# A change to a kernel

A Trainium2 kernel in Tile. Each change is traced through the code before it is run; then its result is given, and at the end why.

## The kernel

This version passes the check below. Parts that the changes do not touch are left out, as marked.

~~~python
import math
from contextlib import ExitStack
import concourse.bass as bass
import concourse.tile as tile
from concourse import mybir
from concourse.bass import ds
from concourse._compat import with_exitstack
F32 = mybir.dt.float32
BF = mybir.dt.bfloat16
I32 = mybir.dt.int32
AF = mybir.ActivationFunctionType
OP = mybir.AluOpType
AX = mybir.AxisListType
# ... lines 14 to 23 stand in the diff
@with_exitstack
def gnn_kernel(ctx: ExitStack, tc: tile.TileContext, x, src, dst, ea, Ws, Wes, a_srcs, a_dsts, a_edges,
               biases, mid_ws, theta_w, phi_w, fc1_w, bn0_g, bn0_b, bn1_g, bn1_b, out, E):
    nc = tc.nc
    N, D = x.shape
    L = Ws.shape[0]
    ED = Wes.shape[1]
    MID = mid_ws.shape[0]
    CE = src.shape[1]
    EP = P * CE
    NB = -(-N // P)
# ... lines 35 to 47 stand in the diff
    nc.gpsimd.iota(iota, pattern=[[1, P]], base=0, channel_multiplier=0, allow_small_or_imprecise_dtypes=True)
    pcol = const.tile([P, 1], F32, name="pcol")
    nc.gpsimd.iota(pcol, pattern=[[0, 1]], base=0, channel_multiplier=1, allow_small_or_imprecise_dtypes=True)
    ident = const.tile([P, P], F32, name="ident")
    nc.vector.tensor_scalar(ident, iota, pcol, None, op0=OP.is_equal)
    onesq = const.tile([P, P], F32, name="onesq")
    nc.vector.memset(onesq, 1.0)
    onec = onesq[:, 0:1]
# ... lines 56 to 58 left out
    nc.vector.tensor_copy(iotab, iota)
    identb = const.tile([P, P], BF, name="identb")
    nc.vector.tensor_copy(identb, ident)
# ... lines 62 to 76 stand in the diff
    neq_d = dram.tile([Q // GQ, P, GQ, P], BF, name="neq_d")
    eqt_d = dram.tile([Q // GQ, P, GQ, P], BF, name="eqt_d")
    table = dram.tile([NT, HW], F32, name="table")
# ... lines 80 to 82 left out
    e0_d = dram.tile([C // G, P, G * P], F32, name="e0_d")
# ... lines 84 to 90 left out
        nc.sync.dma_start(t, bass.AP(tensor=vec.tensor, offset=vec.offset, ap=[[1, vec.shape[-1]], [1, 1]]))
    def regs(row, q0, n, engine, top):
# ... lines 93 to 98 stand in the diff
        return a[:, :, None].to_broadcast([P, n, w])
    def norm_relu(h, xt, pool):
# ... lines 101 to 106 left out
        nc.scalar.activation(m, m, AF.Sqrt, bias=epsc, scale=1.0 / D)
# ... lines 108 to 110 left out
    def to_features(hT, h, psum):
        for t in range(0, NB, 4):
            n = min(4, NB - t)
            ps = psum.tile([P, 4, P], F32, name="tf")
# ... lines 115 to 117 left out
    with tc.tile_pool(name="gat", bufs=1) as gp:
# ... lines 119 to 121 left out
        adE = gp.tile([P, Q], F32, name="adE")
        t0E = gp.tile([P, Q], F32, name="t0E")
        ael = gp.tile([P, C], F32, name="ael")
# ... lines 125 to 151 stand in the diff
            if TAIL:
                nc.vector.memset(xt[:, NF, :], 0.0)
# ... lines 154 to 164 stand in the diff
            nc.sync.dma_start(dsti, dst)
            srcu = sp.tile([P, CE], I32, name="srcu")
# ... lines 167 to 178 left out
            VB = sp.tile([P, 8 * L], F32, name="VB")
            nc.vector.memset(VB, 0.0)
            for k in range(8):
# ... lines 182 to 194 stand in the diff
            nc.vector.tensor_tensor(dstf, dstf, fill, OP.add)
            EC = 64
            for c in range(0, CE, EC):
# ... lines 198 to 200 left out
                ps = pp.tile([P, EC * L], F32, name="aep", bufs=2)
# ... lines 202 to 223 left out
            def halves(v, lo, hi):
                t = sp.tile([P, CE], I32, name="hti")
                nc.vector.tensor_single_scalar(t, v, P - 1, op=OP.bitwise_and)
                nc.vector.tensor_copy(lo, t)
                nc.vector.tensor_single_scalar(t, v, 7, op=OP.arith_shift_right)
                nc.vector.tensor_copy(hi, t)
# ... lines 230 to 235 stand in the diff
            nxf = sp.tile([P, 1], F32, name="nxf")
            nc.vector.memset(nxf, BIG)
# ... lines 238 to 244 left out
            up = pp.tile([P, 512], F32, name="bp", bufs=2)
# ... lines 246 to 250 left out
            with tc.If(unsorted > 0):
                key, slot = dstf, fill
                mask = sp.tile([P, CE], I32, name="mask")
                before = sp.tile([P, P], F32, name="before")
# ... lines 255 to 270 left out
                    tq = pp.tile([P, 512], F32, name="bp", bufs=2)
# ... lines 272 to 294 left out
                for c in range(0, CE, EC):
                    n = min(EC, CE - c)
                    rc = sw.tile([P, EC, R], F32, name="rec", bufs=3)
                    nc.sync.dma_start(rc[:, :n], old[:, c:c + n, :])
                    records(rc[:, :n, :], c, n)
# ... lines 300 to 307 stand in the diff
            nc.tensor.matmul(cp[:, 0, :], upto, nv, start=True, stop=True)
# ... lines 309 to 318 stand in the diff
            nc.vector.tensor_copy(tl, ni)
            be = sp.tile([P, 3, NB], F32, name="be")
            nc.vector.tensor_tensor_scan(be[:, 0, :], onesq[:, :NB], tl, 0.0, OP.mult, OP.add)
# ... lines 322 to 325 left out
            nc.vector.scalar_tensor_tensor(be[:, 2, :], be[:, 1, :], float(-K * P), be[:, 2, :], op0=OP.mult, op1=OP.add)
            bt = sp.tile([NB, 3, P], F32, name="bt")
            tp = pp.tile([P, 512], F32, name="bp", bufs=2)
# ... lines 329 to 334 stand in the diff
            tb = sp.tile([P, Q], F32, name="tb")
            for c in range(0, Q, 512):
                n = min(512, Q - c)
                tp = pp.tile([P, 512], F32, name="bp", bufs=2)
# ... lines 339 to 344 left out
            for r, w in enumerate((HW, L, P, 3 * P)):
                nc.vector.tensor_scalar(tbi[32 * r:32 * r + 1], tb[32 * r:32 * r + 1], float(w), None, op0=OP.mult)
            nc.vector.tensor_scalar(tb128, tb, float(P), None, op0=OP.mult)
            nc.gpsimd.iota(posb, pattern=[[K * P, Q]], base=0, channel_multiplier=K, allow_small_or_imprecise_dtypes=True)
# ... lines 349 to 355 stand in the diff
                n = min(512, Q - c)
                tp = pp.tile([P, 512], F32, name="bp", bufs=2)
                nc.tensor.matmul(tp[:, :n], bt[:, 2, :], tboh[:, c:c + n], start=True, stop=True)
                nc.vector.tensor_tensor(posb[:, c:c + n], posb[:, c:c + n], tp[:, :n], OP.add)
# ... lines 360 to 438 stand in the diff
            nc.vector.tensor_tensor(aeloop, ael5, last_bc(rd, NB, L), OP.mult)
        def heads(l, lp, pp):
            w = lp.tile([P, HW], F32, name="w")
            nc.sync.dma_start(w[:, :D], Ws[l])
            for k, a in ((D, a_dsts), (D + 1, a_srcs)):
# ... lines 444 to 446 left out
                nc.vector.scalar_tensor_tensor(wj, w[:, :D], 1.0, ab, op0=OP.mult, op1=OP.mult,
                                               accum_out=w[:, k:k + 1])
            for t in range(0, NB, 3):
                n = min(3, NB - t)
                ps = pp.tile([P, 3, HW], F32, name="hp")
# ... lines 452 to 455 left out
            nc.vector.tensor_copy(nod[:, 1, :], hb[:, :, D + 1])
            nc.vector.memset(hb[:, :, D:D + 1], 1.0)
# ... lines 458 to 464 stand in the diff
                for k, to in ((0, adE), (1, t0E)):
                    tp = pp.tile([NB, P], F32, name="ntp")
                    nc.tensor.transpose(tp, nod[:, k, :], ident)
                    nT = lp.tile([NB, P], F32, name="nT", bufs=2)
                    nc.scalar.copy(nT, tp)
                    for c in range(0, Q, 512):
                        n = min(512, Q - c)
                        ps = pp.tile([P, 512], F32, name="ep")
                        nc.tensor.matmul(ps[:, :n], nT, tboh[:, c:c + n], start=True, stop=True)
                        nc.scalar.copy(to[:, c:c + n], ps[:, :n])
                rem = lp.tile([P, Q], F32, name="rem")
# ... lines 476 to 508 stand in the diff
                    nc.vector.tensor_tensor_scan(TS[:, q0 + 1:q0 + 1 + GQ], rst, tm, TS[:, q0:q0 + 1], OP.add, OP.max)
                    u = ep.tile([P, 2, GQ], F32, name="u")
                    nc.vector.tensor_tensor(u[:, 0, :], TS[:, sl], rst, OP.add)
# ... lines 512 to 516 left out
                    cor = ep.tile([P, GQ], F32, name="cor")
                    nc.vector.tensor_tensor(cor, m[:, 0, :], m[:, 1, :], OP.subtract)
# ... lines 519 to 527 stand in the diff
                    nc.vector.tensor_tensor(v, t, last_bc(am[:, :, 0], GQ, K), OP.add)
                    nc.vector.scalar_tensor_tensor(v, v, SLOPE_ATT, v, op0=OP.mult, op1=OP.max)
                    nc.vector.tensor_tensor(v, v, last_bc(am[:, :, 1], GQ, K), OP.subtract)
                    ex = ep.tile([P, GQ, K], F32, name="ex")
                    nc.scalar.activation(ex, v, AF.Exp)
# ... lines 533 to 552 stand in the diff
            bb = lp.tile([P, D], F32, name="bb")
            bc_row(bb, biases[l])
            nc.vector.tensor_tensor(cn, hb[:, :, :D], last_bc(rd, NB, D), OP.mult)
            nc.vector.tensor_tensor(cn, cn, mid_bc(bb, NB, D), OP.add)
        with tc.tile_pool(name="row", bufs=1) as sp, tc.tile_pool(name="roww", bufs=3) as sw, \
                tc.tile_pool(name="rowp", bufs=1, space=PSUM) as pp:
            rows(sp, sw, pp)
            with tc.tile_pool(name="ln1", bufs=1) as lp, tc.tile_pool(name="ln1p", bufs=1, space=PSUM) as p1:
# ... lines 561 to 563 left out
        with tc.tile_pool(name="fo", bufs=1) as lp, tc.tile_pool(name="fp", bufs=2, space=PSUM) as pp:
# ... lines 565 to 568 left out
        for i in range(MID):
            attention(i + 1)
            with tc.tile_pool(name="mid", bufs=1) as lp, tc.tile_pool(name="midw", bufs=2) as lw, \
                    tc.tile_pool(name="midp", bufs=2, space=PSUM) as pp:
# ... lines 573 to 590 left out
                    py = pp.tile([P, 4 * P], F32, name="py")
# ... lines 592 to 597 left out
        with tc.tile_pool(name="res", bufs=1) as lp:
# ... lines 599 to 606 left out
    with tc.tile_pool(name="ec", bufs=1) as gp:
        A = gp.tile([P, NB, D], F32, name="A")
        Af = A.rearrange("p b d -> p (b d)")
        h2 = gp.tile([P, NB, D], F32, name="h2")
        A3 = gp.tile([P, NB, 3, D], BF, name="A3")
        A3f = A3.rearrange("p b k d -> p (b k d)")
# ... lines 613 to 618 left out
        S0, SC0, S1, PAD, MU1, V1, SC1, SH1, T0, T1 = (sc[:, k:k + 1] for k in range(10))
        with tc.tile_pool(name="ecn", bufs=1) as lp, tc.tile_pool(name="ecp", bufs=2, space=PSUM) as pp:
# ... lines 621 to 649 left out
            nc.vector.tensor_tensor(Bt, A, A3[:, :, 0, :], OP.subtract)
            nc.vector.tensor_copy(A3[:, :, 1, :], Bt)
# ... lines 652 to 684 stand in the diff
            nc.vector.reciprocal(T0, T0)
            nc.vector.tensor_tensor(to, T0, gamma, OP.mult)
        scale_of(SC0, S0, bn[:, 0:1])
        npad = float(C * P - E)
        with tc.tile_pool(name="p2", bufs=3) as ep, tc.tile_pool(name="p2p", bufs=4, space=PSUM) as pp:
            nc.vector.tensor_scalar(T1, bn[:, 1:2], 0.0, None, op0=OP.max)
            ps = pp.tile([P, 1], F32, name="padp", bufs=1)
            nc.tensor.matmul(ps, fT, T1, start=True, stop=True)
# ... lines 693 to 699 stand in the diff
                for q in range(G // 4):
                    ps = pp.tile([P, 512], F32, name="eps")
# ... lines 702 to 707 stand in the diff
            nc.vector.tensor_scalar(MU1, MU1, 1.0 / E, None, op0=OP.mult)
            nc.vector.tensor_scalar(T1, MU1, -1.0, None, op0=OP.mult)
# ... lines 710 to 721 left out
            nc.vector.tensor_tensor(SH1, SC1, T1, OP.mult)
            nc.vector.tensor_tensor(SH1, SH1, bn[:, 3:4], OP.add)
# ... lines 724 to 739 stand in the diff
                nc.sync.dma_start(neq, neq_d[i])
# ... lines 741 to 768 stand in the diff
            nc.sync.dma_start(out[:NF * P, :].rearrange("(t q) d -> q t d", q=P), A[:, :NF, :])
            if TAIL:
# ... lines 771 to 774 left out
def kernel(**inputs):
# ... lines 776 to 792 left out
    for name in _INS:
        arrays[f"in_{name}_dram"] = a[name]
        args.append(nc.dram_tensor(f"in_{name}_dram", a[name].shape, _mybir.dt.from_np(a[name].dtype),
                                   kind="ExternalInput").ap())
    args.append(nc.dram_tensor("out_0_dram", a['x'].shape, _mybir.dt.float32, kind="ExternalOutput").ap())
# ... lines 798 to 801 left out
~~~

## The check

Each version is built for the chip and then run in the instruction-level simulator with its race detector on. The run must end, and the outputs must be finite and agree with the reference within bounds. A version can fail by a data race, a semaphore race, a deadlock, NaN or inf, wrong values, a read of memory that it has not written, or a refusal by the build. The simulator fills memory that was never written with NaN and refuses most reads of bytes that still belong to an earlier tile. Tile gives a tile its slot at its first write; tiles of one tag take their slots in the order in which the code first writes them, while other ready work may be reordered; a deadlock over slots is found when the kernel is built. The race detector takes semaphore waits and drains, with what follows from them, as order. Queue order serves between TensorE's matmuls and transposes, except in the row-tile case below; on another engine it does not order a compute instruction's write after an earlier compute instruction's read, whatever the distance. It also counts as data races, when nothing orders them, two engines on one PSUM bank and 32-partition quadrant, reads included; two matmuls from different row tiles of one tiling mode into one bank and quadrant; and two Pool instructions in which different Q7 cores both read or both write the same 16 partitions, the cores being counted from each operand's start partition. A wait on an engine's compute instruction covers its earlier compute instructions. Most reads of SBUF or PSUM bytes last written under another tensor's name are refused, padding included.

## Change 1, to the kernel above

~~~diff
--- before.py
+++ after.py
@@ -14,10 +14,12 @@
 PSUM = bass.MemoryType.PSUM
 DVE = mybir.EngineType.DVE
 ACT = mybir.EngineType.Activation
+PE = mybir.EngineType.PE
 P = 128
-K = 2
+K = 4
 G = 16
 GQ = G // K
+RQ = 16
 R = 8
 BIG = 1.0e30
 ALPHA, THETA, SLOPE_ATT, SLOPE_MID, EPS = 0.2, 0.2, 0.2, 0.01, 1e-5
@@ -35,13 +37,14 @@
     NF, TAIL = N // P, N % P
     Q = ((E + (K - 1) * N) // K + (P - 1) * NB) // P
     Q = -(-Q // GQ) * GQ
+    QM = min(Q, GQ * -(-((2 * E + (K - 1) * N) // (2 * K * P) + NB // 2 + 1) // GQ))
     C = K * Q
     NP = NB * P
     HW = D + 2
     ZROW = NP
     NT = 2 * NP + 1
-    S = (EP + 4) * R
-    assert L == 5 and D == P and K == 2 and ED * 8 == P and CE >= P
+    S = (EP + 2 * K) * R
+    assert L == 5 and D == P and K == 4 and ED * 8 == P and CE >= P
     const = ctx.enter_context(tc.tile_pool(name="const", bufs=1))
     dram = ctx.enter_context(tc.tile_pool(name="dram", bufs=1, space=bass.MemoryType.DRAM))
     iota = const.tile([P, P], F32, name="iota")
@@ -62,15 +65,16 @@
     epsc = const.tile([P, 1], F32, name="epsc")
     nc.vector.memset(epsc, EPS)
     srci = const.tile([P, C], I32, name="srci")
-    va = const.tile([P, C], F32, name="va")
     dl = const.tile([P, Q], F32, name="dl")
     reset = const.tile([P, Q], F32, name="reset")
     tboh = const.tile([NB, Q], F32, name="tboh")
     tbi = const.tile([97, Q], I32, name="tbi")
     deg = const.tile([P, NB], F32, name="deg")
+    padn = const.tile([P, NB], F32, name="padn")
+    more = const.tile([1, 1], I32, name="more")
     outdeg = const.tile([P, NB], F32, name="outdeg")
     aeloop = const.tile([P, NB, L], F32, name="aeloop")
-    rec_d = dram.tile([2 * S // (K * R), K * R], F32, name="rec_d")
+    rec_d = dram.tile([S // R, K * R], F32, name="rec_d")
     lin = [dram.tile([EP, R], F32, name=f"lin{k}") for k in range(2)]
     vd = dram.tile([ED, L], F32, name="vd")
     ae_d = dram.tile([L, P, C], F32, name="ae_d")
@@ -93,6 +97,16 @@
         _, r = nc.values_load_multi_w_load_instructions(
             tbi[32 * row:32 * row + 1, ds(q0, n)], engines=[engine], min_val=0, max_val=top, skip_runtime_bounds_check_because="tile buckets are below NB")
         return r
+    def over(step, do, before=None):
+        for q0 in range(0, QM, step):
+            do(q0, min(step, QM - q0))
+        if QM < Q:
+            n = nc.values_load_multi_w_load_instructions(more, min_val=0, max_val=Q, skip_runtime_bounds_check_because="a count of blocks")[1][0]
+            with tc.If(n > 0):
+                if before:
+                    before()
+                for q0 in range(QM, Q, step):
+                    do(q0, min(step, Q - q0))
     def mid_bc(a, n, w):
         return a[:, None, :].to_broadcast([P, n, w])
     def last_bc(a, n, w):
@@ -125,27 +139,26 @@
         TS = gp.tile([P, Q + 1], F32, name="TS")
         nod = gp.tile([P, 2, NB], F32, name="nod")
         R6 = gp.tile([P, Q, 6], BF, name="R6")
-        oneb = gp.tile([P, 1], BF, name="oneb")
-        nc.vector.memset(oneb, 1.0)
         zr = gp.tile([P, HW], F32, name="zr")
         nc.vector.memset(zr, 0.0)
         nc.scalar.dma_start(table[ZROW:ZROW + 1, :], zr[:1])
         nc.scalar.dma_start(btable[ZROW:ZROW + 1, :], zr[:1, :D])
         nc.scalar.dma_start(table[NP + 1:, :].rearrange("(t q) w -> q t w", q=P), mid_bc(zr, NB, HW))
-        slo, shi = (R6.rearrange("p q k -> p (q k)")[:, k * CE:(k + 1) * CE] for k in range(2))
-        posb, vos, tb128 = adE, t0E, TS[:, 1:]
-        def count(to, lo, hi, sw, pp):
+        slo = gp.tile([P, CE], BF, name="slo")
+        shi = gp.tile([P, CE], BF, name="shi")
+        posb, vos, tb128, padq = adE, t0E, TS[:, 1:], R6[:, :, 0]
+        def count(to, lo, hi, sw, pp, c0=0, c1=CE):
             po = pp.tile([P, NB], F32, name="po", bufs=1)
-            for c in range(0, CE, G):
-                n = min(G, CE - c)
+            for c in range(c0, c1, G):
+                n = min(G, c1 - c)
                 ol = sw.tile([P, G, P], BF, name="ol", bufs=2)
                 nc.vector.tensor_tensor(ol[:, :n], mid_bc(iotab, n, P), last_bc(lo[:, c:c + n], n, P), OP.is_equal)
                 oo = sw.tile([P, G, NB], BF, name="oo", bufs=2)
                 nc.vector.tensor_tensor(oo[:, :n], mid_bc(iotab[:, :NB], n, NB), last_bc(hi[:, c:c + n], n, NB), OP.is_equal)
                 for j in range(n):
-                    nc.tensor.matmul(po, ol[:, j, :], oo[:, j, :], start=(c + j == 0), stop=(c + j == CE - 1))
+                    nc.tensor.matmul(po, ol[:, j, :], oo[:, j, :], start=(c + j == c0), stop=(c + j == c1 - 1))
                 yield
-            nc.vector.tensor_copy(to, po)
+            nc.vector.tensor_tensor(to, to, po, OP.add)
         def first(lp, pp):
             xt = hbf[:, :NB * D].rearrange("p (b d) -> p b d", d=D)
             hn = lp.tile([P, NB, D], F32, name="hn")
@@ -154,11 +167,12 @@
             rows_in(xt, x)
             norm_relu(hn, xt, lp)
             to_features(xT, hn, pp)
-        def three(to, v, tmp):
-            nc.vector.tensor_copy(to[:, :, 0], v)
-            nc.vector.tensor_tensor(tmp, v, to[:, :, 0], OP.subtract)
-            nc.vector.tensor_copy(to[:, :, 1], tmp)
-            nc.vector.tensor_tensor(to[:, :, 2], tmp, to[:, :, 1], OP.subtract)
+        def three(to, v, tmp=None):
+            tmp = v if tmp is None else tmp
+            nc.vector.tensor_copy(to[..., 0], v)
+            nc.vector.tensor_tensor(tmp, v, to[..., 0], OP.subtract)
+            nc.vector.tensor_copy(to[..., 1], tmp)
+            nc.vector.tensor_tensor(to[..., 2], tmp, to[..., 1], OP.subtract)
         with tc.tile_pool(name="sort", bufs=1) as sp, tc.tile_pool(name="sortw", bufs=2) as sw, \
                 tc.tile_pool(name="sortp", bufs=1, space=PSUM) as pp:
             dsti = sp.tile([P, CE], I32, name="dsti")
@@ -182,13 +196,16 @@
                 nc.sync.dma_start(VB[ED * k:ED * (k + 1), L * k:L * (k + 1)], vd)
             rf = rec_d.rearrange("a b -> (a b)")
             def records(t, c, n):
-                for o, q in ((0, nc.sync), (S - R, nc.scalar)):
-                    q.dma_start(rf[o:o + EP * R].rearrange("(p w) -> p w", p=P)[:, c * R:(c + n) * R], t.rearrange("p c r -> p (c r)"))
-            tailp = sp.tile([1, 5, R], F32, name="tailp")
+                for k in range(K):
+                    o = k * (S - R)
+                    (nc.scalar if k % 2 else nc.sync).dma_start(rf[o:o + EP * R].rearrange("(p w) -> p w", p=P)[:, c * R:(c + n) * R], t.rearrange("p c r -> p (c r)"))
+            tailp = sp.tile([1, 3 * K, R], F32, name="tailp")
             nc.vector.memset(tailp, 0.0)
             nc.vector.memset(tailp[:, :, 0:2], float(NP))
-            for o, n in ((0, 3), (S - R, 5)):
-                nc.sync.dma_start(rf[o + EP * R:o + (EP + n) * R].rearrange("(a w) -> a w", a=1), tailp[:, :n].rearrange("a c r -> a (c r)"))
+            for k in range(K):
+                o = k * (S - R) + EP * R
+                n = ((k + 1) * (S - R) if k < K - 1 else K * S) - o
+                nc.sync.dma_start(rf[o:o + n].rearrange("(a w) -> a w", a=1), tailp[:, :n // R].rearrange("a c r -> a (c r)"))
             fill, dstf, cum = (xT[:, k * CE:(k + 1) * CE] for k in range(3))
             nc.vector.tensor_copy(dstf, dsti)
             nc.vector.tensor_scalar(fill, dstf, 0.0, float(NP + 1), op0=OP.is_lt, op1=OP.mult)
@@ -230,6 +247,8 @@
             dlo = sp.tile([P, CE], BF, name="dlo")
             dhi = sp.tile([P, CE], BF, name="dhi")
             halves(dsti, dlo, dhi)
+            nc.vector.memset(deg, 0.0)
+            nc.vector.memset(outdeg, 0.0)
             for _ in count(deg, dlo, dhi, sw, pp):
                 pass
             halves(srcu, slo, shi)
@@ -300,8 +319,9 @@
             ni = sp.tile([P, NB], I32, name="ni")
             nv = sp.tile([P, NB], F32, name="nv")
             nc.vector.tensor_scalar(ni, deg, float(K - 1), None, op0=OP.add)
-            nc.vector.tensor_single_scalar(ni, ni, 1, op=OP.arith_shift_right)
+            nc.vector.tensor_single_scalar(ni, ni, K.bit_length() - 1, op=OP.arith_shift_right)
             nc.vector.tensor_copy(nv, ni)
+            nc.vector.scalar_tensor_tensor(padn, nv, float(K), deg, op0=OP.mult, op1=OP.subtract)
             upto = sp.tile([P, P], F32, name="upto")
             nc.vector.tensor_scalar(upto, iota, pcol, None, op0=OP.is_ge)
             cp = pp.tile([P, 3, NB], F32, name="cp")
@@ -309,10 +329,7 @@
             nc.tensor.matmul(cp[:, 1, :], onesq, nv, start=True, stop=True)
             nc.tensor.matmul(cp[:, 2, :], onesq, deg, start=True, stop=True)
             vo = sp.tile([P, NB], F32, name="vo")
-            nc.vector.tensor_copy(ni, deg)
-            nc.vector.tensor_single_scalar(ni, ni, 1, op=OP.bitwise_and)
-            nc.vector.tensor_scalar(vo, ni, -1.0e6, 1.0e6, op0=OP.mult, op1=OP.add)
-            nc.vector.tensor_tensor(vo, vo, cp[:, 0, :], OP.add)
+            nc.vector.tensor_copy(vo, cp[:, 0, :])
             tl = sp.tile([P, NB], F32, name="tl")
             nc.vector.tensor_scalar(ni, cp[:, 1, :], float(P - 1), None, op0=OP.add)
             nc.vector.tensor_single_scalar(ni, ni, 7, op=OP.arith_shift_right)
@@ -329,6 +346,7 @@
             for k in range(3):
                 nc.tensor.transpose(tp[:NB, k * P:(k + 1) * P], be[:, k, :], ident)
             nc.vector.tensor_copy(bt.rearrange("b k p -> b (k p)"), tp[:NB, :3 * P])
+            nc.vector.tensor_scalar(more, be[0:1, 0, NB - 1:NB], float(-QM), 0.0, op0=OP.add, op1=OP.max)
             ge = sp.tile([NB, Q], F32, name="ge")
             nc.gpsimd.iota(ge, pattern=[[1, Q]], base=0, channel_multiplier=0, allow_small_or_imprecise_dtypes=True)
             nc.vector.tensor_scalar(ge, ge, bt[:, 0, 0:1], None, op0=OP.is_ge)
@@ -349,7 +367,10 @@
             qi = sp.tile([P, Q], F32, name="qi")
             nc.gpsimd.iota(qi, pattern=[[P, Q]], base=0, channel_multiplier=0, allow_small_or_imprecise_dtypes=True)
             ov = sp.tile([NB, P], F32, name="ov")
+            op = sp.tile([NB, P], F32, name="op")
             tp = pp.tile([P, 512], F32, name="bp", bufs=2)
+            nc.tensor.transpose(tp[:NB, P:2 * P], padn, ident)
+            nc.vector.tensor_copy(op, tp[:NB, P:2 * P])
             nc.tensor.transpose(tp[:NB, :P], vo, ident)
             nc.vector.scalar_tensor_tensor(ov, bt[:, 1, :], float(P), tp[:NB, :P], op0=OP.mult, op1=OP.add)
             for c in range(0, Q, 512):
@@ -360,79 +381,84 @@
                 tp = pp.tile([P, 512], F32, name="bp", bufs=2)
                 nc.tensor.matmul(tp[:, :n], ov, tboh[:, c:c + n], start=True, stop=True)
                 nc.vector.tensor_tensor(vos[:, c:c + n], tp[:, :n], qi[:, c:c + n], OP.subtract)
+                tp = pp.tile([P, 512], F32, name="bp", bufs=2)
+                nc.tensor.matmul(tp[:, :n], op, tboh[:, c:c + n], start=True, stop=True)
+                nc.scalar.copy(padq[:, c:c + n], tp[:, :n])
         def rows(sp, sw, pp):
-            more = count(outdeg, slo, shi, sw, pp)
             ael5 = sp.tile([P, NB, L], F32, name="ael5")
             nc.vector.memset(ael5, 0.0)
             d5 = ael5.rearrange("p b k -> p (b k)")
-            for q0 in range(0, Q, GQ):
-                sl = slice(q0, q0 + GQ)
-                cm = sw.tile([P, GQ, P], BF, name="cm")
-                nc.vector.tensor_tensor(cm, mid_bc(iota, GQ, P), last_bc(vos[:, sl], GQ, P), OP.is_ge)
-                pn = pp.tile([P, GQ], F32, name="pn")
-                for j in range(GQ):
-                    nc.tensor.matmul(pn[:, j:j + 1], cm[:, j, :], oneb, start=True, stop=True)
-                nf = sw.tile([P, GQ], F32, name="nf")
-                nc.vector.tensor_tensor(nf, posb[:, sl], pn, OP.subtract)
-                ix = sw.tile([P, 2, GQ], I32, name="ix")
-                nc.vector.tensor_scalar(ix[:, 0, :], nf, float(EP), None, op0=OP.min)
-                nc.vector.tensor_single_scalar(ix[:, 1, :], ix[:, 0, :], 1, op=OP.arith_shift_right)
-                nc.vector.tensor_single_scalar(ix[:, 0, :], ix[:, 0, :], 1, op=OP.bitwise_and)
-                rowi = sw.tile([P, GQ], I32, name="rowi")
-                nc.vector.scalar_tensor_tensor(rowi, ix[:, 0, :], float(S // (K * R)), ix[:, 1, :], op0=OP.mult, op1=OP.add)
-                rg = sw.tile([P, GQ, K, R], F32, name="rg", bufs=4)
-                for j in range(GQ):
+            def some(q0, n):
+                sl = slice(q0, q0 + n)
+                cm = sw.tile([P, RQ, P], BF, name="cm")
+                nc.vector.tensor_tensor(cm[:, :n], mid_bc(iota, n, P), last_bc(vos[:, sl], n, P), OP.is_ge)
+                pn = pp.tile([P, RQ], F32, name="pn")
+                for j in range(n):
+                    nc.tensor.matmul(pn[:, j:j + 1], cm[:, j, :], padq[:, q0 + j:q0 + j + 1], start=True, stop=True)
+                nf = sw.tile([P, RQ], F32, name="nf")
+                nc.vector.tensor_tensor(nf[:, :n], posb[:, sl], pn[:, :n], OP.subtract)
+                ix = sw.tile([P, 2, RQ], I32, name="ix")
+                nc.vector.tensor_scalar(ix[:, 0, :n], nf[:, :n], float(EP), None, op0=OP.min)
+                nc.vector.tensor_single_scalar(ix[:, 1, :n], ix[:, 0, :n], K.bit_length() - 1, op=OP.arith_shift_right)
+                nc.vector.tensor_single_scalar(ix[:, 0, :n], ix[:, 0, :n], K - 1, op=OP.bitwise_and)
+                rowi = sw.tile([P, RQ], I32, name="rowi")
+                nc.vector.scalar_tensor_tensor(rowi[:, :n], ix[:, 0, :n], float(S // (K * R)), ix[:, 1, :n], op0=OP.mult, op1=OP.add)
+                rg = sw.tile([P, RQ, K, R], F32, name="rg", bufs=3)
+                for j in range(n):
                     nc.gpsimd.indirect_dma_start(
                         out=rg[:, j, :, :].rearrange("p k r -> p (k r)"), out_offset=None, in_=rec_d,
                         in_offset=bass.IndirectOffsetOnAxis(ap=rowi[:, j:j + 1], axis=0))
-                nc.vector.tensor_tensor(dl[:, sl], rg[:, :, 0, 1], tb128[:, sl], OP.subtract)
-                c0 = K * q0
-                vq = va[:, c0:c0 + G].rearrange("p (q k) -> p q k", k=K)
-                nc.vector.tensor_scalar(vq[:, :, 0], dl[:, sl], float(P), None, op0=OP.is_lt)
-                nc.vector.tensor_tensor(vq[:, :, 1], rg[:, :, 1, 1], rg[:, :, 0, 1], OP.is_equal)
-                nc.vector.tensor_tensor(vq[:, :, 1], vq[:, :, 1], vq[:, :, 0], OP.mult)
-                s = sw.tile([P, GQ, K], F32, name="s")
-                fl = sw.tile([P, GQ], F32, name="fl")
-                nc.vector.scalar_tensor_tensor(fl, rg[:, :, 0, 1], 1.0, vq[:, :, 0], op0=OP.add, op1=OP.mult)
-                nc.vector.scalar_tensor_tensor(s[:, :, 0], rg[:, :, 0, 0], float(-ZROW), vq[:, :, 0], op0=OP.add, op1=OP.mult)
-                nc.vector.scalar_tensor_tensor(s[:, :, 1], rg[:, :, 1, 0], float(-ZROW), fl, op0=OP.add, op1=OP.subtract)
-                nc.vector.tensor_tensor(s[:, :, 1], s[:, :, 1], vq[:, :, 1], OP.mult)
-                nc.vector.tensor_tensor(s[:, :, 1], s[:, :, 1], fl, OP.add)
-                nc.vector.tensor_scalar(srci[:, c0:c0 + G], s.rearrange("p q k -> p (q k)"), float(ZROW), None, op0=OP.add)
-                vs = va[:, c0:c0 + G]
-                ng = sw.tile([P, G], F32, name="ng")
-                nc.vector.tensor_scalar(ng, vs, -1.0, BIG, op0=OP.add, op1=OP.mult)
-                val = sw.tile([P, G, L], F32, name="val")
-                nc.vector.tensor_tensor(val, rg.rearrange("p q k r -> p (q k) r")[:, :, 2:2 + L], last_bc(vs, G, L), OP.mult)
-                aes = sw.tile([P, L, G], F32, name="aes")
-                nc.vector.tensor_tensor(aes.rearrange("p l t -> p t l"), val, last_bc(ng, G, L), OP.add)
-                nc.sync.dma_start(ae_d[:, :, c0:c0 + G].rearrange("l p t -> p l t"), aes)
-                v2 = sw.tile([P, GQ, L], F32, name="v2")
-                vk = val.rearrange("p (q k) l -> p q k l", k=K)
-                nc.vector.tensor_tensor(v2, vk[:, :, 0, :], vk[:, :, 1, :], OP.add)
-                oh = sw.tile([P, GQ, P], BF, name="oh")
-                nc.vector.tensor_tensor(oh, mid_bc(iota, GQ, P), last_bc(dl[:, sl], GQ, P), OP.is_equal)
-                neq = sw.tile([P, GQ, P], BF, name="neqw")
-                nc.scalar.activation(neq, oh, AF.Identity, bias=onec, scale=-1.0)
-                nc.scalar.dma_start(neq_d[q0 // GQ], neq)
-                ohf = sw.tile([P, GQ, P], F32, name="ohf")
-                nc.scalar.copy(ohf, oh)
-                tq = pp.tile([P, GQ, P], BF, name="tq", bufs=2)
-                for j in range(GQ):
-                    nc.tensor.transpose(tq[:, j, :], oh[:, j, :], identb)
-                eqt = sw.tile([P, GQ, P], BF, name="eqtw")
-                nc.scalar.copy(eqt, tq)
-                nc.sync.dma_start(eqt_d[q0 // GQ], eqt)
-                p5 = pp.tile([P, GQ, L], F32, name="p5")
-                for j in range(GQ):
-                    nc.tensor.matmul(p5[:, j, :], ohf[:, j, :], v2[:, j, :], start=True, stop=True)
-                r5 = regs(1, q0, GQ, DVE, (NB - 1) * L)
-                for j in range(GQ):
+                c0, m = K * q0, K * n
+                d0 = rg[:, :n, 0, 1]
+                nc.vector.tensor_tensor(dl[:, sl], d0, tb128[:, sl], OP.subtract)
+                va = sw.tile([P, RQ, K], F32, name="va")
+                vf = va.rearrange("p q k -> p (q k)")[:, :m]
+                nc.vector.tensor_scalar(va[:, :n, 0], dl[:, sl], float(P), None, op0=OP.is_lt)
+                nc.vector.tensor_tensor(va[:, :n, 1:], rg[:, :n, 1:, 1], last_bc(d0, n, K - 1), OP.is_equal)
+                nc.vector.tensor_tensor(va[:, :n, 1:], va[:, :n, 1:], last_bc(va[:, :n, 0], n, K - 1), OP.mult)
+                s = sw.tile([P, RQ, K], F32, name="s")
+                fl = sw.tile([P, RQ, 1], F32, name="fl")
+                nc.vector.scalar_tensor_tensor(fl[:, :n, 0], d0, 1.0, va[:, :n, 0], op0=OP.add, op1=OP.mult)
+                flb = last_bc(fl[:, :n, 0], n, K - 1)
+                nc.vector.scalar_tensor_tensor(s[:, :n, 0], rg[:, :n, 0, 0], float(-ZROW), va[:, :n, 0], op0=OP.add, op1=OP.mult)
+                nc.vector.scalar_tensor_tensor(s[:, :n, 1:], rg[:, :n, 1:, 0], float(-ZROW), flb, op0=OP.add, op1=OP.subtract)
+                nc.vector.tensor_tensor(s[:, :n, 1:], s[:, :n, 1:], va[:, :n, 1:], OP.mult)
+                nc.vector.tensor_tensor(s[:, :n, 1:], s[:, :n, 1:], flb, OP.add)
+                nc.vector.tensor_scalar(srci[:, c0:c0 + m], s.rearrange("p q k -> p (q k)")[:, :m], float(ZROW), None, op0=OP.add)
+                ng = sw.tile([P, RQ * K], F32, name="ng")
+                nc.vector.tensor_scalar(ng[:, :m], vf, -1.0, BIG, op0=OP.add, op1=OP.mult)
+                val = sw.tile([P, RQ * K, L], F32, name="val")
+                nc.vector.tensor_tensor(val[:, :m], rg.rearrange("p q k r -> p (q k) r")[:, :m, 2:2 + L], last_bc(vf, m, L), OP.mult)
+                aes = sw.tile([P, L, RQ * K], F32, name="aes")
+                nc.vector.tensor_tensor(aes[:, :, :m].rearrange("p l t -> p t l"), val[:, :m], last_bc(ng[:, :m], m, L), OP.add)
+                nc.sync.dma_start(ae_d[:, :, c0:c0 + m].rearrange("l p t -> p l t"), aes[:, :, :m])
+                v2 = sw.tile([P, RQ, L], F32, name="v2")
+                nc.vector.tensor_reduce(v2[:, :n], val[:, :m].rearrange("p (q k) l -> p q l k", k=K), AX.X, OP.add)
+                v3 = sw.tile([P, RQ, 3, L], BF, name="v3")
+                three(v3[:, :n].rearrange("p q a l -> p q l a"), v2[:, :n])
+                oh = sw.tile([P, RQ, P], BF, name="oh")
+                nc.vector.tensor_tensor(oh[:, :n], mid_bc(iota, n, P), last_bc(dl[:, sl], n, P), OP.is_equal)
+                neq = sw.tile([P, RQ, P], BF, name="neqw")
+                nc.scalar.activation(neq[:, :n], oh[:, :n], AF.Identity, bias=onec, scale=-1.0)
+                q4 = slice(q0 // GQ, (q0 + n) // GQ)
+                nc.scalar.dma_start(neq_d[q4].rearrange("a p b d -> p a b d"), neq[:, :n].rearrange("p (a b) d -> p a b d", b=GQ))
+                eqt = sw.tile([P, RQ, P], BF, name="eqtw")
+                p5 = pp.tile([P, RQ, 3, L], F32, name="p5")
+                for h in range(0, n, 8):
+                    w = min(8, n - h)
+                    tq = pp.tile([P, 8, P], BF, name="tq", bufs=2)
+                    for j in range(w):
+                        nc.tensor.transpose(tq[:, j, :], oh[:, h + j, :], identb)
+                        nc.tensor.matmul(p5[:, h + j], oh[:, h + j, :], v3[:, h + j], start=True, stop=True)
+                    nc.scalar.copy(eqt[:, h:h + w], tq[:, :w])
+                nc.sync.dma_start(eqt_d[q4].rearrange("a p b d -> p a b d"), eqt[:, :n].rearrange("p (a b) d -> p a b d", b=GQ))
+                s5 = sw.tile([P, RQ, L], F32, name="s5")
+                nc.vector.tensor_reduce(s5[:, :n], p5[:, :n].rearrange("p q a l -> p q l a"), AX.X, OP.add)
+                r5 = regs(1, q0, n, DVE, (NB - 1) * L)
+                for j in range(n):
                     a = d5[:, ds(r5[j], L)]
-                    nc.vector.tensor_tensor(a, a, p5[:, j, :], OP.add)
-                next(more, None)
-            for _ in more:
-                pass
+                    nc.vector.tensor_tensor(a, a, s5[:, j, :], OP.add)
+            over(RQ, some)
             rd = sp.tile([P, NB], F32, name="rd")
             nc.vector.tensor_scalar(rd, deg, 1.0, None, op0=OP.max)
             nc.vector.reciprocal(rd, rd)
@@ -458,7 +484,7 @@
             nc.sync.dma_start(table[:NP, :].rearrange("(t q) w -> q t w", q=P), hb)
         def attention(l):
             with tc.tile_pool(name="nod", bufs=1) as lp, tc.tile_pool(name="nodp", bufs=2, space=PSUM) as pp:
-                nc.scalar.dma_start(ael, ae_d[l])
+                nc.scalar.dma_start(ael[:, :K * QM], ae_d[l, :, :K * QM])
                 if l:
                     heads(l, lp, pp)
                 nc.vector.tensor_tensor(nod[:, 1, :], nod[:, 1, :], aeloop[:, :, l], OP.add)
@@ -476,33 +502,31 @@
                 three(R6[:, :, 0:3], adE, rem)
                 nc.vector.memset(TS[:, 0:1], -BIG)
             with tc.tile_pool(name="edg", bufs=2) as ep, tc.tile_pool(name="edgp", bufs=2, space=PSUM) as pp:
-                for q0 in range(0, Q, GQ):
+                steps = count(outdeg, slo, shi, ep, pp, CE * l // L, CE * (l + 1) // L)
+                def some(q0, n):
                     c0 = K * q0
                     g = ep.tile([P, G, HW], F32, name="g", bufs=4)
                     for j in range(G):
                         nc.gpsimd.indirect_dma_start(
                             out=g[:, j, :], out_offset=None, in_=table,
                             in_offset=bass.IndirectOffsetOnAxis(ap=srci[:, c0 + j:c0 + j + 1], axis=0))
-                    neq, eqt = [], []
-                    for h in range(0, GQ, 4):
-                        for to, of, name in ((neq, neq_d, "neq"), (eqt, eqt_d, "eqt")):
-                            m4 = ep.tile([P, 4, P], BF, name=name, bufs=6)
-                            nc.sync.dma_start(m4, of[q0 // GQ, :, h:h + 4, :])
-                            to.append(m4)
+                    neq = ep.tile([P, GQ, P], BF, name="neq", bufs=4)
+                    nc.sync.dma_start(neq, neq_d[q0 // GQ])
+                    eqt = ep.tile([P, GQ, P], BF, name="eqt", bufs=4)
+                    nc.sync.dma_start(eqt, eqt_d[q0 // GQ])
                     r = regs(0, q0, GQ, DVE, (NB - 1) * HW)
                     t = ep.tile([P, GQ, K], F32, name="t")
                     tf = t.rearrange("p q k -> p (q k)")
                     nc.vector.tensor_tensor(tf, g[:, :, D + 1], ael[:, c0:c0 + G], OP.add)
                     tk = ep.tile([P, GQ], F32, name="tk")
-                    nc.vector.tensor_tensor(tk, t[:, :, 0], t[:, :, 1], OP.max)
+                    nc.vector.tensor_reduce(tk, t, AX.X, OP.max)
                     tm = ep.tile([P, GQ], F32, name="tm")
-                    for h in range(0, GQ, 4):
-                        z = ep.tile([P, 4, P], F32, name="z", bufs=4)
-                        nc.vector.scalar_tensor_tensor(z, neq[h // 4], -BIG, last_bc(tk[:, h:h + 4], 4, P), op0=OP.mult, op1=OP.add)
-                        xp = pp.tile([P, 4, P], F32, name="xp", bufs=3)
-                        for j in range(4):
-                            nc.tensor.transpose(xp[:, j, :], z[:, j, :], ident)
-                        nc.vector.tensor_reduce(tm[:, h:h + 4], xp, AX.X, OP.max)
+                    z = ep.tile([P, GQ, P], F32, name="z")
+                    nc.vector.scalar_tensor_tensor(z, neq, -BIG, last_bc(tk, GQ, P), op0=OP.mult, op1=OP.add)
+                    xp = pp.tile([P, GQ, P], F32, name="xp", bufs=2)
+                    for j in range(GQ):
+                        nc.tensor.transpose(xp[:, j, :], z[:, j, :], ident)
+                    nc.vector.tensor_reduce(tm, xp, AX.X, OP.max)
                     sl = slice(q0, q0 + GQ)
                     t0, ad, rst = t0E[:, sl], adE[:, sl], reset[:, sl]
                     nc.vector.tensor_tensor(tm, tm, t0, OP.max)
@@ -519,9 +543,9 @@
                     nc.scalar.activation(cor, cor, AF.Exp)
                     tmp = ep.tile([P, GQ], F32, name="tmp")
                     three(R6[:, sl, 3:6], m[:, 1, :], tmp)
-                    me = pp.tile([P, GQ, 6], F32, name="me", bufs=1)
+                    me = pp.tile([P, GQ, 6], F32, name="me", bufs=2)
                     for j in range(GQ):
-                        nc.tensor.matmul(me[:, j, :], eqt[j // 4][:, j % 4, :], R6[:, q0 + j, :], start=True, stop=True)
+                        nc.tensor.matmul(me[:, j, :], eqt[:, j, :], R6[:, q0 + j, :], start=True, stop=True)
                     am = ep.tile([P, GQ, 2], F32, name="am")
                     nc.vector.tensor_reduce(am, me.rearrange("p g (a b) -> p g a b", b=3), AX.X, OP.add)
                     v = ep.tile([P, GQ, K], F32, name="v")
@@ -533,20 +557,22 @@
                     y = ep.tile([P, GQ, D + 1], F32, name="y")
                     for j in range(GQ):
                         nc.scalar.activation(y[:, j, :], g[:, K * j, :D + 1], AF.Identity, bias=zeroc, scale=ex[:, j, 0:1])
-                        nc.vector.scalar_tensor_tensor(y[:, j, :], g[:, K * j + 1, :D + 1], ex[:, j, 1:2], y[:, j, :], op0=OP.mult, op1=OP.add)
-                    oh = []
-                    for h in range(0, GQ, 4):
-                        o4 = ep.tile([P, 4, P], F32, name="oh", bufs=4)
-                        nc.scalar.activation(o4, neq[h // 4], AF.Identity, bias=onec, scale=-1.0)
-                        oh.append(o4)
-                    for k0 in range(0, GQ, 3):
-                        n = min(3, GQ - k0)
-                        op = pp.tile([P, 3, D + 1], F32, name="op", bufs=4)
-                        for j in range(k0, k0 + n):
-                            nc.tensor.matmul(op[:, j - k0, :], oh[j // 4][:, j % 4, :], y[:, j, :], start=True, stop=True)
-                        for j in range(k0, k0 + n):
+                        for k in range(1, K):
+                            nc.vector.scalar_tensor_tensor(y[:, j, :], g[:, K * j + k, :D + 1], ex[:, j, k:k + 1], y[:, j, :], op0=OP.mult, op1=OP.add)
+                    oh = ep.tile([P, GQ, P], F32, name="oh")
+                    nc.scalar.activation(oh, neq, AF.Identity, bias=onec, scale=-1.0)
+                    for h in range(0, GQ, 2):
+                        op = pp.tile([P, 2, D + 1], F32, name="op", bufs=3)
+                        for j in (h, h + 1):
+                            nc.tensor.matmul(op[:, j - h, :], oh[:, j, :], y[:, j, :], start=True, stop=True)
+                        for j in (h, h + 1):
                             a = hbf[:, ds(r[j], D + 1)]
-                            nc.vector.scalar_tensor_tensor(a, a, cor[:, j:j + 1], op[:, j - k0, :], op0=OP.mult, op1=OP.add)
+                            nc.vector.scalar_tensor_tensor(a, a, cor[:, j:j + 1], op[:, j - h, :], op0=OP.mult, op1=OP.add)
+                    if q0 % (5 * GQ) == 0 and q0 < QM:
+                        next(steps, None)
+                over(GQ, some, lambda: nc.scalar.dma_start(ael[:, K * QM:], ae_d[l, :, K * QM:]))
+                for _ in steps:
+                    pass
         def output(cn, l, lp):
             rd = lp.tile([P, NB], F32, name="rdo")
             nc.vector.reciprocal(rd, hb[:, :, D])
@@ -652,33 +678,35 @@
             nc.vector.tensor_tensor(A3[:, :, 2, :], Bt, A3[:, :, 1, :], OP.subtract)
             nc.vector.tensor_scalar(Bt, A, -1.0, None, op0=OP.mult)
             nc.sync.dma_start(btable[NP + 1:, :].rearrange("(t q) d -> q t d", q=P), Bt)
-        st0 = gp.tile([P, C // 4], F32, name="st0")
-        with tc.tile_pool(name="p1", bufs=2) as ep, tc.tile_pool(name="p1p", bufs=6, space=PSUM) as pp:
-            for c0 in range(0, C, G):
+        st0 = gp.tile([P, Q], F32, name="st0")
+        with tc.tile_pool(name="p1", bufs=2) as ep, tc.tile_pool(name="p1p", bufs=4, space=PSUM) as pp:
+            nc.vector.memset(st0, 0.0)
+            def some(q0, n):
+                c0 = K * q0
                 g = ep.tile([P, G, D], F32, name="g1", bufs=4)
                 for j in range(G):
                     nc.gpsimd.indirect_dma_start(
                         out=g[:, j, :], out_offset=None, in_=btable,
                         in_offset=bass.IndirectOffsetOnAxis(ap=srci[:, c0 + j:c0 + j + 1], axis=0))
-                r = regs(3, c0 // K, GQ, ACT, (NB - 1) * 3 * P)
-                for q in range(0, G, 4):
-                    if q % 8 == 0:
-                        eqt = ep.tile([P, 4, P], BF, name="eqt1", bufs=6)
-                        nc.sync.dma_start(eqt, eqt_d[c0 // G, :, q // K:q // K + 4, :])
-                    ps = pp.tile([P, 4, P], F32, name="xps")
-                    for j in (0, 2):
-                        ac = ep.tile([P, 3, D], BF, name="ac", bufs=6)
-                        nc.scalar.copy(ac.rearrange("p k d -> p (k d)"), A3f[:, ds(r[(q + j) // K], 3 * D)])
-                        for k in range(3):
-                            nc.tensor.matmul(ps[:, j:j + 2, :], ac[:, k, :], mid_bc(eqt[:, (q % 8 + j) // K, :], K, P), start=(k == 0), stop=False)
-                        for i in (j, j + 1):
-                            nc.tensor.matmul(ps[:, i, :], g[:, q + i, :], ident, start=False, stop=(i > j))
-                    xs = ep.tile([P, 4, P], F32, name="xs", bufs=8)
-                    nc.vector.tensor_copy(xs, ps)
-                    sq = ep.tile([P, 4, P], F32, name="sq")
-                    i = (c0 + q) // 4
-                    nc.scalar.activation(sq, ps, AF.Square, accum_out=st0[:, i:i + 1])
-                    nc.sync.dma_start(e0_d[c0 // G, :, q * P:(q + 4) * P], xs.rearrange("p a b -> p (a b)"))
+                r = regs(3, q0, GQ, PE, (NB - 1) * 3 * P)
+                eqt = ep.tile([P, GQ, P], BF, name="eqt1", bufs=4)
+                nc.sync.dma_start(eqt, eqt_d[q0 // GQ])
+                ar = pp.tile([P, GQ, D], F32, name="ar", bufs=2)
+                for j in range(GQ):
+                    for k in range(3):
+                        nc.tensor.matmul(ar[:, j, :], eqt[:, j, :], A3f[:, ds(r[j] + k * D, D)], start=(k == 0), stop=(k == 2))
+                xs = ep.tile([P, G, P], F32, name="xs", bufs=3)
+                for j in range(GQ):
+                    xe = ep.tile([P, K, D], F32, name="xe", bufs=4)
+                    nc.vector.tensor_tensor(xe, g[:, K * j:K * j + K, :], mid_bc(ar[:, j, :], K, D), OP.add)
+                    ps = pp.tile([P, K, P], F32, name="xps")
+                    for k in range(K):
+                        nc.tensor.transpose(ps[:, k, :], xe[:, k, :], ident)
+                    nc.vector.tensor_copy(xs[:, K * j:K * j + K, :], ps)
+                    sq = ep.tile([P, K, P], F32, name="sq")
+                    nc.scalar.activation(sq, ps, AF.Square, accum_out=st0[:, q0 + j:q0 + j + 1])
+                nc.sync.dma_start(e0_d[c0 // G], xs.rearrange("p a b -> p (a b)"))
+            over(GQ, some)
         nc.vector.tensor_reduce(S0, st0, AX.X, OP.add)
         def scale_of(to, s, gamma):
             nc.scalar.activation(T0, s, AF.Sqrt, bias=epsc, scale=1.0 / E)
@@ -693,7 +721,10 @@
             nc.vector.tensor_copy(PAD, ps)
             NS = C // 4
             st = ep.tile([P, NS * 2, 3], F32, name="st", bufs=1)
-            for i in range(C // G):
+            nc.vector.memset(st, 0.0)
+            nc.vector.tensor_scalar(st[:, 2 * K * QM // 4:, 1], st[:, 2 * K * QM // 4:, 1], PAD, None, op0=OP.add)
+            def some(q0, n):
+                i = q0 // GQ
                 xs = ep.tile([P, G * P], F32, name="x2")
                 nc.sync.dma_start(xs, e0_d[i])
                 nc.scalar.activation(xs, xs, AF.Relu, bias=bn[:, 1:2], scale=SC0)
@@ -702,6 +733,7 @@
                     nc.tensor.matmul(ps, fT, xs[:, q * 512:(q + 1) * 512], start=True, stop=True)
                     k = (i * (G // 4) + q) * 2
                     nc.vector.bn_stats(st[:, k:k + 2, :].rearrange("p a b -> p (a b)"), ps)
+            over(GQ, some)
             nc.vector.tensor_reduce(S1, st[:, :, 1], AX.X, OP.add)
             nc.vector.tensor_scalar(T0, PAD, -npad, None, op0=OP.mult)
             nc.vector.scalar_tensor_tensor(MU1, S1, 256.0, T0, op0=OP.mult, op1=OP.add)
@@ -724,16 +756,20 @@
         nc.vector.memset(A, 0.0)
         fs = gp.tile([P, D], F32, name="fs")
         shr = gp.tile([P, D], F32, name="shr")
+        padr = gp.tile([P, D], F32, name="padr")
+        nc.vector.scalar_tensor_tensor(T0, PAD, SC1, SH1, op0=OP.mult, op1=OP.add)
+        nc.vector.tensor_scalar(T0, T0, 0.0, None, op0=OP.max)
         with tc.tile_pool(name="p4w", bufs=1, space=PSUM) as pp:
-            tw = pp.tile([P, 2, D], F32, name="tw")
-            for k, v in enumerate((SC1, SH1)):
+            tw = pp.tile([P, 3, D], F32, name="tw")
+            for k, v in enumerate((SC1, SH1, T0)):
                 nc.tensor.transpose(tw[:, k, :], v.to_broadcast([P, P]), ident)
             nc.vector.tensor_tensor(fs, fT, tw[:, 0, :], OP.mult)
             nc.vector.tensor_copy(shr, tw[:, 1, :])
+            nc.vector.tensor_copy(padr, tw[:, 2, :])
         with tc.tile_pool(name="p4", bufs=3) as ep, tc.tile_pool(name="p4p", bufs=4, space=PSUM) as pp:
-            for i in range(C // G):
-                c0 = i * G
-                r = regs(2, c0 // K, GQ, DVE, (NB - 1) * P)
+            def some(q0, n):
+                i = q0 // GQ
+                r = regs(2, q0, GQ, DVE, (NB - 1) * P)
                 es = ep.tile([P, G, P], F32, name="e4")
                 nc.sync.dma_start(es.rearrange("p a b -> p (a b)"), e0_d[i])
                 neq = ep.tile([P, GQ, P], BF, name="neq4")
@@ -741,28 +777,32 @@
                 nc.scalar.activation(es, es, AF.Relu, bias=bn[:, 1:2], scale=SC0)
                 oh = ep.tile([P, GQ, P], F32, name="oh4", bufs=2)
                 nc.scalar.activation(oh, neq, AF.Identity, bias=onec, scale=-1.0)
-                rt = ep.tile([P, G, P], F32, name="rt", bufs=2)
-                for q in range(0, G, 4):
-                    ps = pp.tile([P, 4, P], F32, name="rps")
-                    for j in range(4):
-                        nc.tensor.matmul(ps[:, j, :], es[:, q + j, :], fs, start=True, stop=True)
-                    nc.vector.tensor_tensor(rt[:, q:q + 4, :], ps, mid_bc(shr, 4, P), OP.add)
+                rt = ep.tile([P, GQ, K, P], F32, name="rt", bufs=2)
+                for q in range(GQ):
+                    ps = pp.tile([P, K, P], F32, name="rps")
+                    for k in range(K):
+                        nc.tensor.matmul(ps[:, k, :], es[:, K * q + k, :], fs, start=True, stop=True)
+                    nc.vector.tensor_tensor(rt[:, q], ps, mid_bc(shr, K, P), OP.add)
                 nc.scalar.activation(rt, rt, AF.Relu)
-                for q in range(0, GQ, 4):
-                    po = pp.tile([P, 4, P], F32, name="pos")
-                    for k in range(q, q + 4):
-                        j = K * k
-                        nc.vector.scalar_tensor_tensor(rt[:, j, :], rt[:, j + 1, :], va[:, c0 + j + 1:c0 + j + 2], rt[:, j, :], op0=OP.mult, op1=OP.add)
-                        nc.tensor.matmul(po[:, k - q, :], oh[:, k, :], rt[:, j, :], start=True, stop=True)
-                    for k in range(q, q + 4):
-                        a = Af[:, ds(r[k], D)]
-                        nc.vector.tensor_tensor(a, a, po[:, k - q, :], OP.add)
+                r2 = ep.tile([P, GQ, K // 2, P], F32, name="r2", bufs=2)
+                nc.vector.tensor_tensor(r2, rt[:, :, :K // 2, :], rt[:, :, K // 2:, :], OP.add)
+                po = pp.tile([P, GQ, P], F32, name="pos")
+                for q in range(GQ):
+                    for k in range(K // 2):
+                        nc.tensor.matmul(po[:, q, :], oh[:, q, :], r2[:, q, k, :], start=(k == 0), stop=(k == K // 2 - 1))
+                for q in range(GQ):
+                    a = Af[:, ds(r[q], D)]
+                    nc.vector.tensor_tensor(a, a, po[:, q, :], OP.add)
+            over(GQ, some)
         with tc.tile_pool(name="fin", bufs=1) as lp:
             x1 = lp.tile([P, NB, D], F32, name="x1")
             nc.sync.dma_start(x1, x1_d)
             rd = lp.tile([P, NB], F32, name="rdf")
             nc.vector.tensor_scalar(rd, deg, 1.0, None, op0=OP.max)
             nc.vector.reciprocal(rd, rd)
+            pa = lp.tile([P, NB, D], F32, name="pa")
+            nc.vector.tensor_tensor(pa, mid_bc(padr, NB, D), last_bc(padn, NB, D), OP.mult)
+            nc.vector.tensor_tensor(A, A, pa, OP.subtract)
             nc.vector.tensor_tensor(A, A, last_bc(rd, NB, D), OP.mult)
             nc.vector.tensor_tensor(A, A, h2, OP.add)
             nc.vector.scalar_tensor_tensor(A, A, 0.0, x1, op0=OP.max, op1=OP.add)
~~~

### Trace

1. Hunks, in order.
- Constants: K=4, GQ=4, RQ=16, `PE`.
- `QM` new, `S=(EP+8)*8`.
- Const `va` removed; `padn`, `more` added; `rec_d` holds 4·S words.
- `over`: blocks below QM always, the rest under `tc.If`.
- `slo`, `shi` become tiles; `padq=R6[:,:,0]`; `count` takes a range and adds into `to`.
- `three` uses `...` and may work in place.
- `records`, `tailp`: four shifted copies.
- Memsets of `deg`, `outdeg`.
- Shift by 2, `padn`, `vo`, `more`, `op`, `padq` fill.
- `rows`: 16-wide blocks; PSUM `pn`, `p5`, `tq`.
- `attention`: split `ael` load, `count` interleaved; PSUM `xp`, `me`, `op`, `po`.
- p1: `ar`, PE registers, transposes, `st0`.
- p2: `st` preset.
- p4 and fin: `padr`, `r2`, `pa`.

2. `rec_d` addressing. Copy k starts at k(S−8). Record ix=4m+k lies at k(S−8)+8(4m+k)=kS+32m. `rowi=k*(S//32)+m` addresses word kS+32m, the same place. S/32=(EP+8)/4 is whole because EP=128·CE. Tails: for k=0..2, n=(S−8)−8EP=7 records; for k=3, n=4S−3(S−8)−8EP=11 records; `tailp` has 12. The copies abut and end at 4S. With ix=EP the gather reads records EP..EP+3 of copy 0; with ix=EP−1 it reads up to EP+2 of copy 3. Both were written.

3. Row positions. `nv=(deg+3)>>2`, `padn=4*nv-deg`, in 0..3 and exact in bf16. `matmul(tp, op, tboh)` gives `padq[p,q]`, the pad count of node p in the bucket of tile q, for all Q columns. `cm[p,j,row]` is 1 once the row has passed the inclusive end `vos`; `pn` sums those pads. Node 0 with degree 5 has two rows and pad 3: row 2 has posb 8 and position 8−3=5, the first edge of node 1. `padq` aliases `R6`, which `three(R6[:,:,0:3],...)` overwrites only after `rows`; it is one tile, so the write follows the reads. The two transposes into one `tp` bank have a VectorE copy between them, on one tile whose cross-engine bank accesses Tile serialises.

4. PSUM banks, 8 available.
- `edgp`: `xp` 2048 B ×2, `me` ×2, `op` 2·129·4=1032 B ×3, `po` ×1 = 8. The old set 3+1+4 already used 8, so the omitted lines hold no further PSUM tile there.
- `rowp`: `pn` 1, `p5` 960 B 1, `tq` 2048 B ×2 = 4, one fewer than before, beside `ln1p`.
- `p1p`: 2+4=6. `p4p`: 4+4=8. `tw`: 1536 B.

5. Accumulation flags. The Trainium skill, page "PSUM — Partial Sum Buffer", states that a first matmul clears the written-bits of its whole bank, on the 32-partition quadrants it writes, but not the data, so two open groups in one bank and quadrant that both start with such a matmul conflict. `ar[:,j]` runs k=0,1,2 before j+1 starts; `pos[:,q]` runs k=0,1 before q+1. Earlier columns keep their data. The `po` group of `count` stays open across trips, but it owns its bank; `start=(c+j==c0)` and `stop=(c+j==c1-1)` bracket the range. `p5` matmuls are single and share no bank with `tq`.

6. `count` in attention. Ranges CE·l//5 tile 0..CE for l=0..4. `next` fires at q0=0,20,40,… only while `q0 < QM`, so never inside the `If`; `for _ in steps` drains the rest. `outdeg` is zeroed before the first add. `po` is one tile per call, so no slot is awaited. The calls for all five l and the reader of `outdeg` are in omitted lines; the printed `ec` section follows every attention call.

7. Skipped branch: does anything read unwritten columns ≥QM? `srci`, `dl`, `ae_d`, `neq_d`, `eqt_d`, `e0_d` are written and read under the same `over` bounds and the same `more`. The unconditional load is `ael[:, :K*QM]`. `st0` is read whole, and `memset(st0, 0.0)` covers it. `st` is read whole: block q0 starts at k=(q0/4·4)·2=2q0, so the skipped part starts at 2QM=`2*K*QM//4`; its means are set to `PAD`, which `-npad*PAD` over C·P−E slots cancels. The variance lines 710–721 are left out. When the branch is taken, `bn_stats` overwrites those entries and `before()` loads the rest of `ael`.

8. Partial blocks. QM and Q are multiples of 4, so n is 4, 8, 12 or 16 in `rows` and 4 elsewhere. For n=12: h=0 has w=8, h=8 has w=4; `eqt[:, :12]` is fully written and `q4` spans three entries. Every read in `some` is sliced to `:n` or `:m`.

9. Slot masks. `va[...,1:]` is (dst equals slot-0 dst)·valid. A pad slot gets `s=fl`, index NP+1+d; an empty row gets ZROW. In attention `ng=-BIG` sends the exponent to 0; slot 0 of a valid row is real, so the `tk` max is finite. `three(v3, v2)` in place writes part 0, subtracts into `v2`, then forms parts 1 and 2 from it; `s5` sums the parts.

10. p1. `ar[row]=A[dst]` from `eqt` as stationary and `A3f[:, ds(r+k*D, D)]` as moving, both bf16; the largest end is (NB−1)·384+384, the row length. `xe=g+ar` has one PSUM input. A pad slot gives −A+A≈0, an empty row 0. The VectorE copy and ScalarE `Square` read one `xps` tile, which the bank tracking orders. Whether a register offset on a moving operand builds, the Trainium skill does not say; the same holds for 16 registers per load in `regs(1, q0, n, DVE, ...)` and for `...` indexing.

11. p4. Without the `va` mask each pad slot adds relu(PAD·SC1+SH1) to its node. `T0` computes that, `padr` is its transpose, and `A -= padr*padn` removes it `padn` times per node before the division. Empty rows have `oh=0`. `r2` adds slots (0,2) and (1,3), and the two matmuls sum all four.

12. SBUF. `slo`/`shi` add 4·CE bytes, const `va` frees 4·C, Q-sized tiles shrink, `pa` adds 512·NB. N and E are not given, so no total can be formed.

13. Weighing. No printed line shows a fault: indices, banks, flags and both branch outcomes close. The riskiest new access is the whole-tile read of `st` and `st0` with the branch skipped, closed by `nc.vector.memset(st, 0.0)`, the `PAD` preset and `nc.vector.memset(st0, 0.0)`. The remaining doubt is a build refusal over the PE register offset, register count or space. The version is expected to pass.

Verdict before the run: it passes the check (chance of passing: 66 in 100).

### Result

The version passed the check. It also gave the right result on a Trainium2 chip.

## Why change 1 passed

A near version produced NaN or inf:

~~~text
NonfiniteError: ae_d_90 has 20480 nan elements, 8.403361344537815%
~~~

From that version to this one:

~~~diff
--- before.py
+++ after.py
@@ -98,5 +98,5 @@
             tbi[32 * row:32 * row + 1, ds(q0, n)], engines=[engine], min_val=0, max_val=top, skip_runtime_bounds_check_because="tile buckets are below NB")
         return r
-    def over(step, do):
+    def over(step, do, before=None):
         for q0 in range(0, QM, step):
             do(q0, min(step, QM - q0))
@@ -104,4 +104,6 @@
             n = nc.values_load_multi_w_load_instructions(more, min_val=0, max_val=Q, skip_runtime_bounds_check_because="a count of blocks")[1][0]
             with tc.If(n > 0):
+                if before:
+                    before()
                 for q0 in range(QM, Q, step):
                     do(q0, min(step, Q - q0))
@@ -483,5 +485,5 @@
         def attention(l):
             with tc.tile_pool(name="nod", bufs=1) as lp, tc.tile_pool(name="nodp", bufs=2, space=PSUM) as pp:
-                nc.scalar.dma_start(ael, ae_d[l])
+                nc.scalar.dma_start(ael[:, :K * QM], ae_d[l, :, :K * QM])
                 if l:
                     heads(l, lp, pp)
@@ -569,5 +571,5 @@
                     if q0 % (5 * GQ) == 0 and q0 < QM:
                         next(steps, None)
-                over(GQ, some)
+                over(GQ, some, lambda: nc.scalar.dma_start(ael[:, K * QM:], ae_d[l, :, K * QM:]))
                 for _ in steps:
                     pass
~~~

The weak place is the conditional half of `over`. Blocks from `QM` to `Q` run only under `tc.If(n > 0)`, so `rows` writes `ae_d[:, :, c0:c0 + m]` beyond `K * QM` only when that branch is taken. The rule comes from the code and the check: an unconditional read must stay within unconditional writes, since the simulator fills unwritten memory with NaN.

The near version kept `nc.scalar.dma_start(ael, ae_d[l])`. Its message gives 20480 NaN at 8.403%, so 243712 elements in all, or 128 × 1904: one layer of `ae_d`, with C=1904 and Q=476. The NaN part is 20480/128 = 160 columns = 4 × 40 blocks, so QM=436. This matches a skipped branch. The message names no instruction; the reader is that load: it reads exactly one `ae_d[l]`, and it is the only unconditional memory access that the diff changes.

The same line was safe in the K=2 kernel, where `for q0 in range(0, Q, GQ)` wrote every column. This version loads `ael[:, :K * QM]` and moves the rest into `before()`, inside the `If`. The other whole-tile reads, of `st0` and `st`, are covered by their memsets and the `PAD` preset.

The taken branch was likely not exercised by these inputs. The near version on a chip: not run.

The trace in hindsight. Step 7 decided it: it tested columns ≥QM and named the split load `ael[:, :K*QM]` and `before()`. Step 13 ranked `st` and `st0` as riskiest; the near version broke at `ae_d`.

One false clause, step 6: "The calls for all five l … are in omitted lines". `attention(i + 1)` is printed; only the calls `attention(0)` and `attention(L - 1)` are omitted. The tail, bank and `2QM` counts recompute correctly.

Steps 4, 6 and 7 leaned on left-out lines (`ln1p`, the `outdeg` reader, the variance). The build and the chip result settle the PE register offset, 16 registers per load, `...` indexing and SBUF space. Step 7's taken-branch claim: likely not run.

To carry over. When a change moves the last trips of a producer loop under a runtime `If`, list every later load or reduction that covers the whole buffer. Each must be cut to the unconditional range, placed under the same condition, or preceded by a fill.
